# A change to a kernel

A Trainium2 kernel in raw Bass. Each change is traced through the code before it is run; then its result is given, and at the end why.

## The inputs

From the reference program:

~~~python
kernel_name = 'mk_seq_preln_d1_jaxref_r4_f7f46e'
_drawn_inputs = setup_inputs
def setup_inputs(seed: int=0):
    np.random.seed(seed)
    _w = jnp.asarray
    def _L0_attn_setup():
        import jax, jax.numpy as jnp
        import numpy as np
        B, S, D, N = (16, 512, 256, 16)
        key = jax.random.key(seed)
        ks = jax.random.split(key, 8)
        sc = lambda d: 1.0 / np.sqrt(d)
        return {'x': jax.random.normal(ks[0], (B, S, D), jnp.float32), 'WA': jax.random.normal(ks[1], (N, D), jnp.float32) * sc(D), 'WB': jax.random.normal(ks[2], (N, D), jnp.float32) * sc(D), 'WC': jax.random.normal(ks[3], (D, N), jnp.float32) * sc(N), 'WD': jax.random.normal(ks[4], (D, D), jnp.float32) * sc(D), 'bD': jax.random.normal(ks[5], (D,), jnp.float32) * 0.01, 'Wg': jax.random.normal(ks[6], (D, D), jnp.float32) * sc(D), 'bg': jax.random.normal(ks[7], (D,), jnp.float32) * 0.01}
    _L0_attn_in = _L0_attn_setup()
    def _L0_ffn_setup():
        import jax, jax.numpy as jnp
        import numpy as np
        B, S, H = (2, 512, 256)
        E, K, F_EXP, F_SHARED = (16, 2, 128, 256)
        key = jax.random.key(seed)
        ks = jax.random.split(key, 9)
        sc = 1.0 / np.sqrt(H)
        scf = 1.0 / np.sqrt(F_EXP)
        scfs = 1.0 / np.sqrt(F_SHARED)
        return {'x': jax.random.normal(ks[0], (B, S, H), dtype=jnp.float32), 'router_w': jax.random.normal(ks[1], (H, E), dtype=jnp.float32) * sc, 'gate_w': jax.random.normal(ks[2], (E, H, F_EXP), dtype=jnp.float32) * sc, 'up_w': jax.random.normal(ks[3], (E, H, F_EXP), dtype=jnp.float32) * sc, 'down_w': jax.random.normal(ks[4], (E, F_EXP, H), dtype=jnp.float32) * scf, 'shared_gate_w': jax.random.normal(ks[5], (H, F_SHARED), dtype=jnp.float32) * sc, 'shared_up_w': jax.random.normal(ks[6], (H, F_SHARED), dtype=jnp.float32) * sc, 'shared_down_w': jax.random.normal(ks[7], (F_SHARED, H), dtype=jnp.float32) * scfs}
    _L0_ffn_in = _L0_ffn_setup()
    _d = {'L0_attn_x': _L0_attn_in['x'], 'L0_attn_WA': _L0_attn_in['WA'], 'L0_attn_WB': _L0_attn_in['WB'], 'L0_attn_WC': _L0_attn_in['WC'], 'L0_attn_WD': _L0_attn_in['WD'], 'L0_attn_bD': _L0_attn_in['bD'], 'L0_attn_Wg': _L0_attn_in['Wg'], 'L0_attn_bg': _L0_attn_in['bg'], 'L0_ffn_router_w': _L0_ffn_in['router_w'], 'L0_ffn_gate_w': _L0_ffn_in['gate_w'], 'L0_ffn_up_w': _L0_ffn_in['up_w'], 'L0_ffn_down_w': _L0_ffn_in['down_w'], 'L0_ffn_shared_gate_w': _L0_ffn_in['shared_gate_w'], 'L0_ffn_shared_up_w': _L0_ffn_in['shared_up_w'], 'L0_ffn_shared_down_w': _L0_ffn_in['shared_down_w']}
    _x0 = _d['L0_attn_x']
    _d['L0_attn_x'] = jax.random.normal(jax.random.fold_in(jax.random.key(seed), 1), (16, 512, 256), dtype=_x0.dtype)
    del _x0
    return _d
def setup_inputs(seed=0):
    import zlib
    import numpy as np
    out = dict(_drawn_inputs(seed))
    spreads = {}
    factors = {'L0_attn_bD': 7.758, 'L0_attn_bg': 8.0}
    for name, (base, spread) in spreads.items():
        noise = np.random.default_rng([zlib.crc32(name.encode()), seed]).standard_normal(out[name].shape)
        drawn = base * np.exp(spread * noise) if base else spread * noise
        out[name] = jnp.asarray(drawn.astype(out[name].dtype))
    for name, factor in factors.items():
        out[name] = (out[name] * factor).astype(out[name].dtype)
    return out
~~~

## The kernel

This version passes the check below. Parts that the changes do not touch are left out, as marked.

~~~python
from contextlib import ExitStack
import concourse.bass as bass
from concourse import mybir
ALU = mybir.AluOpType
ACT = mybir.ActivationFunctionType
AX_X = mybir.AxisListType.X
F32 = mybir.dt.float32
F32R = mybir.dt.float32r
BF16 = mybir.dt.bfloat16
I32 = mybir.dt.int32
U32 = mybir.dt.uint32
P = 128
EPS = 1e-5
RSQRT_SEED = 1597463007.0
def preln_gated_scan_and_routed_experts(nc, x, wa_t, wb_t, wc_t, wgd_t, bias, router_w, gate_w, up_w, down_w,
                                        shared_gu, shared_down, out):
    B, S, D = x.shape
    N = wa_t.shape[1]
    E = router_w.shape[1]
    F = gate_w.shape[2]
    TOP = 2
    T = B * S
    KC = D // P
    J = S // P
    REGION = T + P
    ROWS = E // 2 * REGION
    HALF = 2 * (-(-(T // P + E - 1) // 8) * 4)
    PAIRS = HALF
    TILES = 2 * PAIRS
    GU = KC * 2 * F
    NOWHERE = 2 ** 30
    W = 16
    SLOTS = 4
    RING = 8
    META0, H2, META1, ROW = D, D + 4, 2 * D + 4, 2 * D + 8
    assert D == KC * P and F == P and D == 2 * F and E == B and E % 2 == 0 and GU == 2 * D and B == 16
    assert HALF <= P and HALF % 8 == 0 and SLOTS * J == 2 * RING
    best_rows = nc.dram_tensor("best_rows", (ROWS, META1), F32, kind="Internal").ap()
# ... lines 39 to 42 left out
    with ExitStack() as ctx:
        def sb(name, shape, dt=F32):
            return ctx.enter_context(nc.sbuf_tensor(name, shape, dt))
        def psum(name, shape, dt=F32):
            return ctx.enter_context(nc.psum_tensor(name, shape, dt))
        def sem(name):
            return ctx.enter_context(nc.semaphore(name))
        ring = sb("ring", [P, SLOTS * J, ROW])
        ident = sb("ident", [P, P])
# ... lines 52 to 55 left out
        ones = sb("ones", [P, P], BF16)
        chosen_sum = sb("chosen_sum", [P, J, TOP, E], BF16)
        slot0 = sb("slot0", [P, 2, J], I32)
        result_row = sb("result_row", [P, J], I32)
        starts = sb("starts", [1, TOP * P], I32)
        weights_at = sb("weights_at", [1, TILES], I32)
        per_expert = sb("per_expert", [P, 4, TOP, E])
        growth = sb("growth", [P, 4, TOP, E])
        grown = sb("grown", [P, 4, TOP, E])
# ... lines 65 to 78 stand in the diff
        xn = sb_a("xn", [P, J, D])
        wab = [sb_a(f"wab{a}", [P, KC, P], F32R) for a in range(2)]
# ... lines 81 to 115 left out
        late = raw_w[:].rearrange("q e w -> q (e w)")
        def staged(b, size, at=0):
# ... lines 118 to 122 left out
        raw_wrt, zeros = staged(5, KC * E), staged(5, S, S)
# ... lines 124 to 132 stand in the diff
        repeated = sb("repeated", [P, TOP * P])
        repeats = sb("repeats", [P, TOP, P], I32)
        target = sb("target", [P, RING, 2], I32)
# ... lines 136 to 140 left out
        misc = psum("misc", [P, 512])
# ... lines 142 to 144 left out
        raw_w_in = sem("raw_w_in")
# ... lines 146 to 155 left out
        raw_down_in = sem("raw_down_in")
        w_hi_ready = sem("w_hi_ready")
        w_lo_ready = sem("w_lo_ready")
        wd_hi_ready = sem("wd_hi_ready")
        wd_lo_ready = sem("wd_lo_ready")
# ... lines 161 to 176 left out
        c_done = sem("c_done")
        c_ready = sem("c_ready")
        xc_ready = sem("xc_ready")
        gated_ready = sem("gated_ready")
        x1_ready = sem("x1_ready")
# ... lines 182 to 195 left out
        slots_ready = sem("slots_ready")
# ... lines 197 to 199 left out
        probs_ready = sem("probs_ready")
# ... lines 201 to 208 left out
        id_ready = sem("id_ready")
        result_row_ready = sem("result_row_ready")
        sent0 = [sem(f"sent0{i}") for i in range(4)]
        sent1 = [sem(f"sent1{i}") for i in range(4)]
        count_done = sem("count_done")
# ... lines 214 to 219 stand in the diff
        bt_done = sem("bt_done")
# ... lines 221 to 238 left out
        def wait_apart(eng, semaphore, value):
            eng.wait_ge(semaphore, value)
            eng.nop(nofuse=True)
        def known(s, least):
            return not isinstance(s, int) or s >= least
# ... lines 244 to 258 left out
        def _(sp):
            def load_x(b, m, n):
                if known(b, SLOTS):
                    wait_apart(sp, xc_ready, 2 * (b - SLOTS) + 2)
                sp.dma_start(xs[:, J * m:J * m + J, :], x_blocks[:, b, :, :]).then_inc(x_in[m], W)
            def load_expert(e):
                gate_up = raw_w[:, bass.ds(e, 1), :].rearrange("q e (c g f) -> q e c g f", c=KC, g=2)[:, 0]
                sp.dma_start(gate_up[:, :, 0, :], gate_w[e].rearrange("(c q) f -> q c f", q=P)).then_inc(raw_w_in, W)
                sp.dma_start(gate_up[:, :, 1, :], up_w[e].rearrange("(c q) f -> q c f", q=P)).then_inc(raw_w_in, W)
                sp.dma_start(raw_down[:, bass.ds(e, 1), :], down_w[e][:, None, :]).then_inc(raw_down_in, W)
# ... lines 269 to 286 left out
            load_x(3, 3, 0)
            def fill(rows, at, end, semaphore):
                regions = rows.rearrange("(g r) d -> r g d", r=REGION)
                nowhere = fill_rows[:, None, at:end].to_broadcast([P, E // 2, end - at])
                sp.dma_start(regions[0:P], nowhere).then_inc(semaphore, W)
                sp.dma_start(regions[REGION - P:REGION], nowhere).then_inc(semaphore, W)
            wait_apart(sp, const_ready, 1)
            fill(second_rows, H2, ROW, filled)
            fill(best_rows, 0, META1, filled)
# ... lines 296 to 307 stand in the diff
                wait_apart(sp, sent0[m], W * J * B // SLOTS)
                if m < SLOTS - 1:
                    wait_apart(sp, sent1[m], W * J * B // SLOTS)
            regs = [sp.alloc_register(f"row_reg{m}") for m in range(8)]
# ... lines 312 to 320 stand in the diff
            def load_sums(q, r, at):
                for h in range(2):
                    sp.dma_start(ring[:, 2 * r + h, 0:D], sums[bass.ds(at[h], P), :]).then_inc(sums_in[r], W)
            for i in range(2):
                at = starts_of(8 * i)
# ... lines 326 to 332 stand in the diff
                    for m in range(4):
                        wait_apart(sp, by_sent[4 * g + m], 2 * W * i)
                        load_best(8 * i + 4 * g + m, 4 * g + m, at[2 * m:2 * m + 2])
            n = HALF // 16
            for g in range(2):
                at = starts_of(P + 8 * g)
                for m in range(4):
                    wait_apart(sp, by_sent[4 * g + m], 2 * W * n)
# ... lines 341 to 355 left out
        def _(pe):
            def transposes(bank, at, src, sem_, n=1):
                for k, s in enumerate(src):
                    last = pe.transpose(bank[:, at + P * k:at + P * k + P], s, ident[:])
                last.then_inc(sem_, n)
            def three_passes(dst, lhs, rhs, depth=KC):
                steps = [(a, b, c) for a, b in PASSES for c in range(depth)]
                for m, (a, b, c) in enumerate(steps):
                    last = pe.matmul(dst, lhs(a, c), rhs(b, c), start=m == 0, stop=m == len(steps) - 1)
# ... lines 365 to 374 left out
            def half(s, m, n):
                f, k = s + 1, s
                front, back, tail = has_front(s), has_back(s), known(s, 1)
                last = isinstance(s, int) and s == B
                last_back = isinstance(s, int) and s == B - 1
# ... lines 380 to 392 left out
                def projected(bank, at, g):
                    two = bank[:].rearrange("q (j d) -> q j d", j=2)
                    pe.matmul(two, ones[:], bias_parts[:, None, at:at + D].to_broadcast([P, 2, D]), start=True, stop=False)
                    for h in range(2):
                        rows = slice((2 * g + h) * P, (2 * g + h + 1) * P)
                        for a, b in PASSES:
                            for c in range(KC):
                                end = pe.matmul(two[:, h], xT[a][:, c, rows], wgd[b][:, c, at:at + D], start=False,
                                                stop=at == 0 and h == 1 and (a, b, c) == (1, 0, KC - 1))
                    return end
                def recurrent(g):
# ... lines 404 to 412 left out
                    for onto, start in ((zv[1], False), (c_bank[g], True)):
                        for h in range(2):
                            at = (2 * g + h) * P
                            end = pe.matmul(onto[:, h * D:(h + 1) * D], state_parts[0:96, at:at + P], wc_parts[0:96, :],
                                            start=start, stop=start or h == 1)
                    end.then_inc(c_done, 1)
                def ranks_of(b):
# ... lines 420 to 425 left out
                    for j in range(J):
                        last = pe.matmul(ranks, ones[:], chosen_sum[:, j:j + 1].to_broadcast([P, J, TOP, E]),
# ... lines 428 to 451 left out
                if front:
# ... lines 453 to 458 left out
                    three_passes(misc[:], lambda a, c: wab[a][:, c, :], lambda b, c: xT[b][:, c, :]).then_inc(ab_done, 1)
# ... lines 460 to 462 left out
                if tail and not last:
# ... lines 464 to 466 left out
                if front:
# ... lines 468 to 473 stand in the diff
                if back:
# ... lines 475 to 479 left out
                if back:
                    pe.wait_ge(h2T_ready, 2 * k + 2)
                    if tail:
# ... lines 483 to 487 left out
                    for j in range(J):
                        for a in range(2):
                            for c in range(KC):
                                end = pe.matmul(misc[:, j * 2 * E:(j + 1) * 2 * E], h2T[a][:, c, j * P:(j + 1) * P],
# ... lines 492 to 508 left out
                if last_back:
                    pe.wait_ge(sum_ready, B)
                    pe.wait_ge(rank_out, B)
                    for j in range(J):
                        end = pe.matmul(misc[:, 0:TOP * E], ones[:], chosen_sum[:, j].rearrange("q k e -> q (k e)"),
                                        start=j == 0, stop=j == J - 1)
                    end.then_inc(count_done, 1)
                if back:
                    shared_up(1)
            pe.wait_ge(const_ready, 1)
# ... lines 519 to 529 stand in the diff
                                 start=True, stop=True)
            last.then_inc(count_done, 1)
            gate_up_w = [w.rearrange("q e w -> q (e w)") for w in (w_hi[:], w_lo[:])]
            down_parts = [w.rearrange("q e d -> q (e d)") for w in (wd_hi[:], wd_lo[:])]
            btr, bgu, bth, bdn = (tr[0], tr[1]), (zv[0], zv[1]), (cb, misc), (gu, dn)
            regs = [pe.alloc_register(f"weight_reg{k}") for k in range(12)]
            def rows_transposed(q, r, n):
                p = r % 2
                pe.wait_ge(rows_in[r], 2 * W * (n + 1))
# ... lines 539 to 542 left out
            def gate_up(q, p, at):
# ... lines 544 to 546 left out
                for h in range(2):
                    last = three_passes(bgu[p][:, h * 2 * F:(h + 1) * 2 * F],
# ... lines 549 to 556 left out
            def down(q, p, at):
# ... lines 558 to 560 left out
                for h in range(2):
                    last = three_passes(bdn[p][:, h * D:(h + 1) * D], lambda a, c: b_innerT[a][:, p, h * P:(h + 1) * P],
                                        lambda b, c: down_parts[b][:, bass.ds(at[h], D)], depth=1)
                last.then_inc(bdn_done, 1)
            def eight_pairs(i, last=False):
                for g in range(2):
# ... lines 567 to 569 left out
                    pe.load(use, weights_at[0:1, bass.ds(16 * i + 8 * g - behind, 8 + behind)])
                    at = [pe.snap(w, min_val=0, max_val=(E - 1) * D) for w in use]
                    for m in range(4):
# ... lines 573 to 575 left out
                        if not (last and r == 7):
                            rows_transposed(q + 1, (r + 1) % 8, i + (r == 7))
# ... lines 578 to 585 stand in the diff
                return at
            pe.wait_ge(tab_ready, 2)
            rows_transposed(0, 0, 0)
            eight_pairs(0)
            with pe.Fori(1, PAIRS // 8 - 1) as i:
                eight_pairs(i)
            at = eight_pairs(PAIRS // 8 - 1, last=True)
# ... lines 593 to 596 left out
        def _(act):
# ... lines 598 to 600 left out
            def turned_out(dst, bank, g, done):
                act.activation(dst[:, :, g * 2 * P:(g + 1) * 2 * P].rearrange("q c (h t) -> q h c t", h=2),
                               bank[:].rearrange("q (h c t) -> q h c t", h=2, c=KC), ACT.Copy).then_inc(done, 1)
            def inner_hi(k, c):
# ... lines 605 to 607 left out
                act.activation(innerT[0][:, c, :], act_s[:, c, :], ACT.Copy).then_inc(innerT_hi, 1)
            def half(s, m, n):
                f, k = s + 1, s
# ... lines 611 to 630 stand in the diff
                        act.wait_ge(x1_ready, 2 * f + g)
                    act.activation(gate_t[:], zv[0][:].rearrange("q (j d) -> q j d", j=2), ACT.Tanh,
                                   scale=0.5).then_inc(gate_ready, 1)
                def c_out(g):
                    act.wait_ge(c_done, 2 * f + g + 1)
                    if known(f, 1) or g:
                        act.wait_ge(x1_ready, 2 * f + g)
                    act.activation(x_c[:], c_bank[g][:].rearrange("q (j d) -> q j d", j=2), ACT.Copy).then_inc(c_ready, 1)
# ... lines 639 to 643 left out
                def h2(j):
                    row = ring[:, J * m + j, :]
                    normalise(row[:, H2:META1], row[:, 0:D], j, h2_ready)
                def states_out(q):
                    act.activation(state_parts[q:q + N, :], states[:], ACT.Copy).then_inc(states_hi, 1)
# ... lines 649 to 651 left out
                if front:
                    act.wait_ge(ab_done, f + 1)
                    if known(f, 1):
# ... lines 655 to 667 stand in the diff
                    if known(f, 1):
                        act.wait_ge(c_done, 2 * f)
# ... lines 670 to 686 left out
                if back:
                    if known(k, 1):
                        act.wait_ge(up_done, 2 * k)
# ... lines 690 to 696 stand in the diff
                if back:
                    silu_out(0)
                if xn_next:
                    act.wait_ge(c_done, 2 * f + 2)
# ... lines 701 to 703 left out
                if back:
                    act.wait_ge(below_ready, 2 * k + 2)
                    if known(k, 1):
                        act.wait_ge(probs_ready, k)
# ... lines 708 to 714 stand in the diff
            wgd_in = raw_wgd.rearrange("q (c n) -> q c n", c=KC)
            act.activation(wgd[0][:, :, 0:D], wgd_in[:, :, 0:D], ACT.Copy).then_inc(attn_hi, 1)
            act.activation(wgd[0][:, :, D:2 * D], wgd_in[:, :, D:2 * D], ACT.Copy, scale=-1.0).then_inc(attn_hi, 1)
            act.activation(wc_hi, raw_wc, ACT.Copy).then_inc(attn_hi, 1)
            act.activation(wc_parts[0:64, :], raw_wc[0:64, :], ACT.Copy).then_inc(attn_hi, 1)
            act.activation(state_parts[:], zeros, ACT.Copy).then_inc(attn_hi, 1)
# ... lines 721 to 763 left out
        def _(dve):
# ... lines 765 to 801 left out
            table_steps = (
# ... lines 803 to 814 left out
                lambda: dve.tensor_tensor(off, tile_no[:].to_broadcast([P, TOP]), tiles_before, ALU.subtract),
                lambda: dve.tensor_tensor(limit, limit, room[:, :, 0], ALU.add),
                lambda: dve.scalar_tensor_tensor(over, off, float(P), limit, ALU.mult, ALU.subtract),
                lambda: dve.scalar_tensor_tensor(off, off, float(P), limit, ALU.mult, ALU.min),
                lambda: dve.scalar_tensor_tensor(off, way, 1.0, off, ALU.add, ALU.mult),
                lambda: dve.tensor_scalar(table_cols[:, 2:4], expert, float(E - 1), float(D), ALU.min, ALU.mult),
                lambda: dve.tensor_tensor(table_cols[:, 0:2], off, first, ALU.add),
                lambda: dve.tensor_scalar(past, expert, float(E), float(P), ALU.is_ge, ALU.mult),
# ... lines 823 to 836 stand in the diff
                                         bank[:].rearrange("q (h c t) -> q h c t", h=2, c=KC),
                                         dst[0][:, :, at].rearrange("q c (h t) -> q h c t", h=2).bitcast(F32), ALU.subtract)
            def half(s, m, n):
                f, k, p = s + 1, s, m % 2
                mf, nf, mt = (m + 1) % 4, n + (m == 3), (m + 3) % 4
                front, back, tail = has_front(s), has_back(s), known(s, 1)
                last = isinstance(s, int) and s == B
                last_back = isinstance(s, int) and s == B - 1
# ... lines 845 to 890 left out
                def count(b):
# ... lines 892 to 907 left out
                def odds_of(b):
                    dve.wait_ge(prob_step, 5 * b + 2)
                    dve.scalar_tensor_tensor(odds[:], under[:], 1.0, odds[:], ALU.add, ALU.mult).then_inc(prob_step, 1)
                def odds_total(b):
                    dve.wait_ge(prob_step, 5 * b + 3)
                    dve.tensor_reduce(odds_sum[:], odds[:, :, 0:E], AX_X, ALU.add).then_inc(prob_step, 1)
                def best_weight(b, r):
                    dve.wait_ge(prob_step, 5 * b + 4)
                    dve.reciprocal(ring[:, J * r:J * r + J, META0 + 1], odds_sum[:]).then_inc(prob_step, 1)
# ... lines 917 to 936 stand in the diff
                    for i in range(NEWTON):
# ... lines 938 to 943 stand in the diff
                    newton_op(s + 2, p, 9)
                if front:
                    dve.wait_ge(decay_ready, f + 1)
                    dve.tensor_tensor_scan(states[:], states[:], misc[32:32 + N, :], 0.0,
# ... lines 948 to 954 stand in the diff
                if front:
# ... lines 956 to 974 stand in the diff
                    places_from_base(k - 1)
                    places_chosen(k - 1)
                if front:
# ... lines 978 to 993 stand in the diff
                        turned_rest(h2T, tr[g], g).then_inc(h2T_ready, 1)
                if front:
                    y_stats(0)
                    y_stats(1)
                    y_means(0)
# ... lines 999 to 1006 stand in the diff
                    dve.tensor_reduce(logits[:], both, AX_X, ALU.add).then_inc(logits_ready, 1)
# ... lines 1008 to 1029 left out
                if back:
# ... lines 1031 to 1033 left out
                    dve.tensor_tensor(chosen[:], expert_of_col[:, None, None, :].to_broadcast([P, J, TOP, E]),
                                      best_at[:, :, 0:TOP][:, :, :, None].to_broadcast([P, J, TOP, E]),
                                      ALU.is_equal).then_inc(chosen_ready, 1)
                if front:
                    if back:
                        dve.wait_ge(h2_ready, J * k + J)
                    if xn_next:
                        dve.wait_ge(xn_ready, J * (s + 3))
# ... lines 1042 to 1050 stand in the diff
                    dve.wait_ge(xT_hi, 2 * (s + 2) + 1)
                    turned_rest(xT, tr[0], 0).then_inc(xT_ready, 1)
# ... lines 1053 to 1065 left out
                if last_back:
                    places(k)
                    count(k)
# ... lines 1069 to 1077 stand in the diff
                    ln1_stats(b, b, 0, j)
                for j in range(J):
# ... lines 1080 to 1103 left out
            dve.tensor_tensor(wab[1][:], raw_wab.rearrange("q (c n) -> q c n", c=KC), wab[0][:].bitcast(F32),
                              ALU.subtract).then_inc(attn_lo, 1)
            wgd_in = raw_wgd.rearrange("q (c n) -> q c n", c=KC)
            dve.tensor_tensor(wgd[1][:, :, 0:D], wgd_in[:, :, 0:D], wgd[0][:, :, 0:D].bitcast(F32),
                              ALU.subtract).then_inc(attn_lo, 1)
            dve.scalar_tensor_tensor(wgd[1][:, :, D:2 * D], wgd_in[:, :, D:2 * D], -1.0, wgd[0][:, :, D:2 * D].bitcast(F32),
                                     ALU.mult, ALU.subtract).then_inc(attn_lo, 1)
            dve.tensor_tensor(wc_parts[64:96, :], raw_wc[64:96, :], wc_hi[64:96, :].bitcast(F32),
                              ALU.subtract).then_inc(attn_lo, 1)
            for g in range(2):
                dve.wait_ge(xT_hi, g + 1)
                turned_rest(xT, tr[g], g).then_inc(xT_ready, 1)
# ... lines 1116 to 1126 stand in the diff
                dve.tensor_tensor(bx[1][:, p, :], tr[p][:], bx[0][:, p, :].bitcast(F32), ALU.subtract).then_inc(bx_lo, 1)
            def inner_rest(q, p):
                dve.wait_ge(bh_hi, q + 1)
                dve.tensor_tensor(b_innerT[1][:, p, :], (cb, misc)[p][:, 0:2 * F], b_innerT[0][:, p, :].bitcast(F32),
                                  ALU.subtract).then_inc(bh_ready, 1)
            def results_out(q, r, n, second):
                dve.wait_ge(bdn_done, q + 1)
# ... lines 1134 to 1140 stand in the diff
                    ins = dve.scalar_tensor_tensor(y[:, r, h, :], (gu, dn)[r % 2][:, h * D:(h + 1) * D], row[:, at:at + 1],
                                                   row[:, 0:D], ALU.mult, ALU.add)
                ins.then_inc(by_ready, 1)
            def pair(q, r, n, second, last=False):
                p = r % 2
                if not last:
# ... lines 1147 to 1153 left out
                dve.tensor_tensor(b_inner[:, p, :].rearrange("q (h f) -> q h f", h=2), gu_bank(p)[:, :, F:2 * F],
# ... lines 1155 to 1161 stand in the diff
            dve.tensor_tensor(repeated[:], repeated[:], zv[0][:, 0:TOP * P], ALU.is_lt).then_inc(repeat_step, 1)
# ... lines 1163 to 1183 left out
        def _(pool):
# ... lines 1185 to 1226 left out
            def half(s, m, n):
                f, k = s + 1, s
                mf, mt = (m + 1) % 4, (m + 3) % 4
                front, back, tail = has_front(s), has_back(s), known(s, 1)
                last = isinstance(s, int) and s == B
                def x_plus_c(g):
                    wait_apart(pool, c_ready, 2 * f + g + 1)
                    pool.tensor_tensor(x_c[:], xs[:, J * mf + 2 * g:J * mf + 2 * g + 2, :], x_c[:],
                                       ALU.add).then_inc(xc_ready, 1)
                def inner_lo(b, c):
                    wait_apart(pool, innerT_hi, 2 * b + c + 1)
                    pool.tensor_tensor(innerT[1][:, c, :], act_s[:, c, :], innerT[0][:, c, :].bitcast(F32),
                                       ALU.subtract).then_inc(innerT_ready, 1)
                def send_second(j):
                    pool.indirect_dma_start(
# ... lines 1242 to 1257 stand in the diff
                if tail:
                    wait_apart(pool, slots_ready, 2 * k)
                    wait_apart(pool, probs_ready, k)
                    wait_apart(pool, id_ready, k)
# ... lines 1262 to 1281 stand in the diff
                    if known(k, 1):
                        wait_apart(pool, result_row_ready, k)
                    pool.tensor_copy(ring[:, J * m:J * m + J, META1].bitcast(I32), result_row[:]).then_inc(id_ready, 1)
                    wait_apart(pool, id_ready, k + 1)
                    pool.tensor_scalar(result_row[:], result_row[:], S, None, ALU.add).then_inc(result_row_ready, 1)
                    wait_apart(pool, under_ready, k + 1)
                    if known(k, 1):
                        wait_apart(pool, probs_ready, k)
# ... lines 1290 to 1349 left out
~~~

## The check

Each version is built for the chip and then run in the instruction-level simulator with its race detector on. The run must end, and the outputs must be finite and agree with the reference within bounds. A version can fail by a data race, a semaphore race, a deadlock, NaN or inf, wrong values, a read of memory that it has not written, or a refusal by the build. The simulator fills memory that was never written with NaN and refuses most reads of bytes that still belong to an earlier tile.

## Change 1, to the kernel above

~~~diff
--- before.py
+++ after.py
@@ -65,14 +65,13 @@
         room = sb("room", [P, TOP, E + 1])
         of_tile = sb("of_tile", [P, 8, TOP])
         table_cols = sb("table_cols", [P, 8])
-        bx = [sb(f"bx{a}", [P, 2, 2 * KC * P], F32R) for a in range(2)]
-        b_innerT = [sb(f"b_innerT{a}", [P, 2, 2 * P], F32R) for a in range(2)]
         wd_hi = sb("wd_hi", [P, E, D], F32R)
         part_a = ctx.enter_context(ExitStack())
         def sb_a(name, shape, dt=F32):
             return part_a.enter_context(nc.sbuf_tensor(name, shape, dt))
         raw_w = sb_a("raw_w", [P, E, GU])
         raw_down = sb_a("raw_down", [P, E, D])
+        first_hi = sb_a("first_hi", [P, E // 2, GU], F32R)
         xs = sb_a("xs", [P, SLOTS * J, D])
         wgd = [sb_a(f"wgd{a}", [P, KC, 2 * D], F32R) for a in range(2)]
         xT = [sb_a(f"xT{a}", [P, KC, S], F32R) for a in range(2)]
@@ -124,9 +123,12 @@
         wc_hi = h2T[0][:, 0, 0:D]
         place_i = act_s[:, 0, 0:2 * J * TOP * E].bitcast(I32).rearrange("q (a w e) -> q a w e", a=2, e=E)
         growth_i = act_s[:, 1, 0:2 * TOP * E].bitcast(I32).rearrange("q (a k e) -> q a k e", a=2, k=TOP)
+        assert E // 2 * GU == SLOTS * J * D
         w_lo = sb("w_lo", [P, E, GU], F32R)
         wd_lo = sb("wd_lo", [P, E, D], F32R)
         w_hi = sb("w_hi", [P, E, GU], F32R)
+        bx = [sb(f"bx{a}", [P, 2, 2 * KC * P], F32R) for a in range(2)]
+        b_innerT = [sb(f"b_innerT{a}", [P, 2, 2 * P], F32R) for a in range(2)]
         y = sb("y", [P, RING, 2, D])
         b_silu = sb("b_silu", [P, 2, 2 * F])
         b_inner = sb("b_inner", [P, 2, 2 * F])
@@ -214,6 +216,7 @@
         tab_step = sem("tab_step")
         tab_ready = sem("tab_ready")
         filled = sem("filled")
+        last_sums_sent = sem("last_sums_sent")
         sums_filled = sem("sums_filled")
         rows_in = [sem(f"rows_in{i}") for i in range(8)]
         sums_in = [sem(f"sums_in{i}") for i in range(8)]
@@ -296,12 +299,13 @@
             wait_apart(sp, attn_lo, 4)
             wait_apart(sp, ffn_lo, 3)
             wait_apart(sp, bias_ready, 3)
-            with sp.Fori(1, B // 4) as i:
+            with sp.Fori(1, 3) as i:
                 for m in range(4):
                     load_x(4 * i + m, m, i)
-                    load_expert(4 * i + m - 4)
-            for e in range(B - 4, B):
-                load_expert(e)
+                    load_expert(8 * i + 2 * m - 8)
+                    load_expert(8 * i + 2 * m - 7)
+            for m in range(4):
+                load_x(B - 4 + m, m, B // 4 - 1)
             fill(sums, 0, D, sums_filled)
             wait_apart(sp, tab_ready, 2)
             for m in range(SLOTS):
@@ -312,9 +316,10 @@
             def starts_of(first):
                 sp.load(regs, starts[0:1, bass.ds(first, 8)])
                 return [sp.snap(r, min_val=0, max_val=ROWS - P) for r in regs]
-            def load_best(q, r, at):
+            def load_best(q, r, at, start=0, end=META1):
                 for h in range(2):
-                    sp.dma_start(ring[:, 2 * r + h, 0:META1], best_rows[bass.ds(at[h], P), :]).then_inc(rows_in[r], W)
+                    sp.dma_start(ring[:, 2 * r + h, start:end], best_rows[bass.ds(at[h], P), start:end]).then_inc(
+                        rows_in[r] if end == META1 else sums_in[r], W)
             def load_second(q, r, at):
                 for h in range(2):
                     sp.dma_start(ring[:, 2 * r + h, H2:ROW], second_rows[bass.ds(at[h], P), :]).then_inc(rows_in[r], W)
@@ -326,7 +331,12 @@
                 for m in range(4):
                     if 4 * i + m == RING - RING // SLOTS:
                         wait_apart(sp, sent1[SLOTS - 1], W * J * B // SLOTS)
-                    load_best(4 * i + m, 4 * i + m, at[2 * m:2 * m + 2])
+                    load_best(4 * i + m, 4 * i + m, at[2 * m:2 * m + 2], start=META0)
+            wait_apart(sp, last_sums_sent, W * J)
+            for i in range(2):
+                at = starts_of(8 * i)
+                for m in range(4):
+                    load_best(4 * i + m, 4 * i + m, at[2 * m:2 * m + 2], end=META0)
             with sp.Fori(1, HALF // 16) as i:
                 for g in range(2):
                     at = starts_of(16 * i + 8 * g)
@@ -468,6 +478,12 @@
                     pe.wait_ge(states_ready, f + 1)
                     pe.wait_ge(states_hi, 2 * f + 2)
                     recurrent(0)
+                if last:
+                    pe.wait_ge(tab_step, 18)
+                    for c in range(4):
+                        end = pe.matmul(misc[0:1, c * P:(c + 1) * P], table_cols[:, c:c + 1], ident[:],
+                                        start=True, stop=True)
+                    end.then_inc(count_done, 1)
                 if tail:
                     for j in range(J):
                         shared_down_of(k - 1, j)
@@ -519,11 +535,6 @@
             front_transposes(0, 0)
             front_transposes(0, 1)
             half_steps(pe, half)
-            pe.wait_ge(tab_step, 18)
-            for c in range(4):
-                last = pe.matmul(misc[0:1, c * P:(c + 1) * P], table_cols[:, c:c + 1], ident[:],
-                                 start=True, stop=True)
-            last.then_inc(count_done, 1)
             pe.wait_ge(tab_step, 22)
             for c in range(4, 8):
                 last = pe.matmul(zv[0][:, (c - 4) * P:(c - 3) * P], table_cols[:, c:c + 1].to_broadcast([P, P]), ident[:],
@@ -578,8 +589,8 @@
                         if known(q, 1):
                             inner_turned(q - 1, (m + 1) % 2)
                         if first and m == 0:
-                            pe.wait_ge(w_lo_ready, E // 2)
-                            pe.wait_ge(wd_lo_ready, E // 4)
+                            pe.wait_ge(w_lo_ready, E // 2 + E // 4)
+                            pe.wait_ge(wd_lo_ready, E // 2 + E // 8)
                         gate_up(q, m % 2, at[here:here + 2])
                         if known(q, 2):
                             down(q - 2, m % 2, at[here - 4:here - 2])
@@ -611,20 +622,26 @@
                 front, back, tail = has_front(s), has_back(s), known(s, 1)
                 last_back = isinstance(s, int) and s == B - 1
                 xn_next = not isinstance(s, int) or s + 2 < B
-                pairs_split = 0
-                def expert_hi(count):
-                    nonlocal pairs_split
-                    if last_back:
-                        for e in range(pairs_split, pairs_split + count):
-                            act.activation(w_hi[:, 2 * e:2 * e + 2, :], raw_w[:, 2 * e:2 * e + 2, :], ACT.Copy).then_inc(
-                                w_hi_ready, 1)
-                        pairs_split += count
+                def expert_hi():
+                    if not known(s, 4) or isinstance(s, int) and s >= B:
+                        return
+                    if not isinstance(s, int):
+                        act.wait_ge(raw_w_in, 2 * W * (s - 3))
+                        act.activation(w_hi[:, bass.ds(s - 4, 1), :], raw_w[:, bass.ds(s - 4, 1), :], ACT.Copy).then_inc(
+                            w_hi_ready, 1)
+                        act.wait_ge(raw_down_in, W * (s - 3))
+                        act.activation(wd_hi[:, bass.ds(s - 4, 1), :], raw_down[:, bass.ds(s - 4, 1), :], ACT.Copy).then_inc(
+                            wd_hi_ready, 1)
+                    else:
+                        e = E // 2 + 2 * (s - B + 4)
+                        act.wait_ge(raw_w_in, 2 * W * E)
+                        act.wait_ge(xc_ready, 2 * s + 2)
+                        act.activation(w_hi[:, e:e + 2, :], raw_w[:, e:e + 2, :], ACT.Copy).then_inc(w_hi_ready, 1)
                 def down_hi():
-                    if isinstance(s, int) and B - 3 <= s < B - 1:
-                        if s == B - 3:
-                            act.wait_ge(raw_down_in, W * E)
-                        for e in range((s - B + 3) * E // 2, (s - B + 4) * E // 2, 4):
-                            act.activation(wd_hi[:, e:e + 4, :], raw_down[:, e:e + 4, :], ACT.Copy).then_inc(wd_hi_ready, 1)
+                    if isinstance(s, int) and B - 4 <= s < B - 2:
+                        e = E // 2 + 4 * (s - B + 4)
+                        act.wait_ge(raw_down_in, W * E)
+                        act.activation(wd_hi[:, e:e + 4, :], raw_down[:, e:e + 4, :], ACT.Copy).then_inc(wd_hi_ready, 1)
                 def gates_out(g):
                     act.wait_ge(z_done, 2 * f + g + 1)
                     if known(f, 1) or g:
@@ -655,13 +672,10 @@
                         act.wait_ge(states_ready, f)
                         act.wait_ge(states_hi, 2 * f)
                     act.activation(states[:], misc[0:N, :], ACT.Tanh).then_inc(decay_ready, 1)
+                if not last_back:
+                    expert_hi()
                 if tail:
                     inner_hi(k - 1, 1)
-                if last_back:
-                    act.wait_ge(raw_w_in, 2 * W * E)
-                    act.wait_ge(c_done, 2 * B)
-                    act.wait_ge(x1_ready, 2 * B)
-                expert_hi(2)
                 if front:
                     gates_out(0)
                     act.wait_ge(scanned, f + 1)
@@ -690,7 +704,8 @@
                     for g in range(2):
                         act.wait_ge(t2_done, 2 * k + g + 1)
                         turned_out(h2T[0], tr[g], g, h2T_hi)
-                expert_hi(4)
+                if last_back:
+                    expert_hi()
                 if front:
                     c_out(1)
                 down_hi()
@@ -708,7 +723,6 @@
                     act.activation(under[:], below[:], ACT.Tanh, scale=0.5).then_inc(under_ready, 1)
                     inner_hi(k, 0)
                     silu_out(1)
-                expert_hi(2)
             act.wait_ge(attn_w_in, W * 9)
             act.wait_ge(stage_zeroed, 4)
             act.activation(wab[0][:], raw_wab.rearrange("q (c n) -> q c n", c=KC), ACT.Copy).then_inc(attn_hi, 1)
@@ -823,14 +837,19 @@
                 lambda: dve.scalar_tensor_tensor(over, over, 0.0, past, ALU.max, ALU.add),
                 lambda: dve.tensor_scalar(table_cols[:, 6:8], way, 1.0, None, ALU.add),
                 lambda: dve.scalar_tensor_tensor(table_cols[:, 4:6], way, (P - 1) / 2, over, ALU.mult, ALU.add))
-            def steps_to_table(s, at, end):
-                if isinstance(s, int) and s == B:
-                    for m in range(at, end):
-                        if m == 0:
-                            dve.wait_ge(count_done, 1)
-                        else:
-                            dve.wait_ge(tab_step, m)
-                        table_steps[m]().then_inc(tab_step, 1)
+            def steps_to_table(at, end):
+                for m in range(at, end):
+                    if m == 0:
+                        dve.wait_ge(count_done, 1)
+                    else:
+                        dve.wait_ge(tab_step, m)
+                    table_steps[m]().then_inc(tab_step, 1)
+            def tables_out():
+                dve.wait_ge(count_done, 2)
+                rows_of = misc[0:1, :].rearrange("q (a k t) -> q a k t", a=2, k=TOP)
+                dve.tensor_copy(starts[:], misc[0:1, 0:TOP * P]).then_inc(tab_ready, 1)
+                dve.tensor_copy(weights_at[:].rearrange("q (k t) -> q k t", k=TOP),
+                                rows_of[:, 1, :, 0:HALF]).then_inc(tab_ready, 1)
             def turned_rest(dst, bank, g):
                 at = slice(g * 2 * P, (g + 1) * 2 * P)
                 return dve.tensor_tensor(dst[1][:, :, at].rearrange("q c (h t) -> q h c t", h=2),
@@ -917,20 +936,27 @@
                 def next_newton(i):
                     if front:
                         newton_op(s + 3, 1 - p, i)
-                def expert_lo(count):
-                    nonlocal pairs_split
-                    for e in range(pairs_split, pairs_split + count):
-                        dve.wait_ge(w_hi_ready, e + 1)
-                        dve.tensor_tensor(w_lo[:, 2 * e:2 * e + 2, :], raw_w[:, 2 * e:2 * e + 2, :],
-                                          w_hi[:, 2 * e:2 * e + 2, :].bitcast(F32), ALU.subtract).then_inc(w_lo_ready, 1)
-                    pairs_split += count
+                def expert_lo():
+                    if not known(s, 4) or isinstance(s, int) and s >= B:
+                        return
+                    if not isinstance(s, int):
+                        dve.wait_ge(w_hi_ready, s - 3)
+                        dve.tensor_tensor(w_lo[:, bass.ds(s - 4, 1), :], raw_w[:, bass.ds(s - 4, 1), :],
+                                          w_hi[:, bass.ds(s - 4, 1), :].bitcast(F32), ALU.subtract).then_inc(w_lo_ready, 1)
+                        dve.wait_ge(wd_hi_ready, s - 3)
+                        dve.tensor_tensor(wd_lo[:, bass.ds(s - 4, 1), :], raw_down[:, bass.ds(s - 4, 1), :],
+                                          wd_hi[:, bass.ds(s - 4, 1), :].bitcast(F32), ALU.subtract).then_inc(wd_lo_ready, 1)
+                    else:
+                        e = E // 2 + 2 * (s - B + 4)
+                        dve.wait_ge(w_hi_ready, s - 3)
+                        dve.tensor_tensor(w_lo[:, e:e + 2, :], raw_w[:, e:e + 2, :], w_hi[:, e:e + 2, :].bitcast(F32),
+                                          ALU.subtract).then_inc(w_lo_ready, 1)
                 def down_lo():
-                    if isinstance(s, int) and B - 3 <= s < B - 1:
-                        for e in range((s - B + 3) * E // 2, (s - B + 4) * E // 2, 4):
-                            dve.wait_ge(wd_hi_ready, e // 4 + 1)
-                            dve.tensor_tensor(wd_lo[:, e:e + 4, :], raw_down[:, e:e + 4, :], wd_hi[:, e:e + 4, :].bitcast(F32),
-                                              ALU.subtract).then_inc(wd_lo_ready, 1)
-                pairs_split = 0
+                    if isinstance(s, int) and B - 4 <= s < B - 2:
+                        e = E // 2 + 4 * (s - B + 4)
+                        dve.wait_ge(wd_hi_ready, s - 3)
+                        dve.tensor_tensor(wd_lo[:, e:e + 4, :], raw_down[:, e:e + 4, :], wd_hi[:, e:e + 4, :].bitcast(F32),
+                                          ALU.subtract).then_inc(wd_lo_ready, 1)
                 if isinstance(s, int) and s == -1:
                     dve.wait_ge(ln1_moments, 2 * J)
                     dve.wait_ge(xn_ready, J)
@@ -938,6 +964,8 @@
                         newton_op(1, 1, i)
                 if back:
                     newton_op(s + 2, p, 8)
+                if last:
+                    tables_out()
                 if tail:
                     gated_inner(k - 1, 1)
                 if back:
@@ -948,7 +976,7 @@
                                            ALU.mult, ALU.add).then_inc(scanned, 1)
                 if back:
                     newton_op(s + 2, p, 10)
-                if tail:
+                if tail and not last:
                     odds_of(k - 1)
                 if back:
                     newton_op(s + 2, p, 11)
@@ -956,19 +984,20 @@
                     dve.wait_ge(states_hi, 2 * f + 1)
                     dve.tensor_tensor(state_parts[32:32 + N, :], states[:], state_parts[0:N, :].bitcast(F32),
                                       ALU.subtract).then_inc(states_ready, 1)
-                if tail:
+                if tail and not last:
                     odds_total(k - 1)
                 stats(0)
                 stats(1)
-                if tail:
+                if tail and not last:
                     best_weight(k - 1, mt)
-                steps_to_table(s, 0, 18)
                 stats(2)
                 stats(3)
                 means(0)
                 means(1)
                 means(2)
                 means(3)
+                if not last_back:
+                    expert_lo()
                 if tail and not last:
                     places(k - 1)
                     count(k - 1)
@@ -978,16 +1007,12 @@
                     y_gated(0)
                 if tail and not last:
                     slots(k - 1, mt)
-                if last_back:
-                    expert_lo(2)
                 if tail:
                     add_shared(0)
                 if front:
                     y_sum(0)
                 if tail:
                     add_shared(1)
-                if last_back:
-                    expert_lo(1)
                 if back:
                     for g in range(2):
                         dve.wait_ge(h2T_hi, 2 * k + g + 1)
@@ -999,8 +1024,7 @@
                     y_means(1)
                 if front:
                     y_gated(1)
-                if last_back:
-                    expert_lo(1)
+                down_lo()
                 if back:
                     dve.wait_ge(router_done, k + 1)
                     both = misc[:, 0:J * 2 * E].rearrange("q (j a e) -> q j e a", a=2, e=E)
@@ -1042,9 +1066,6 @@
                     if stats_next:
                         dve.wait_ge(ln1_moments, J * (s + 3) + J)
                     dve.wait_ge(ln2_moments, J * f + J)
-                down_lo()
-                if last_back:
-                    expert_lo(1)
                 next_newton(0)
                 next_newton(1)
                 if xn_next:
@@ -1069,9 +1090,10 @@
                     places_from_base(k)
                     places_chosen(k)
                     slots(k, m)
-                    expert_lo(2)
-                if last:
-                    steps_to_table(s, 18, 22)
+                    odds_of(k)
+                    odds_total(k)
+                    best_weight(k, m)
+                    steps_to_table(0, 22)
             wait_apart(dve, moments_set, 1)
             def first_stats(b):
                 for j in range(J):
@@ -1116,11 +1138,7 @@
             first_stats(1)
             dve.wait_ge(const_ready, 1)
             half_steps(dve, half)
-            dve.wait_ge(count_done, 2)
-            rows_of = misc[0:1, :].rearrange("q (a k t) -> q a k t", a=2, k=TOP)
-            dve.tensor_copy(starts[:], misc[0:1, 0:TOP * P]).then_inc(tab_ready, 1)
-            dve.tensor_copy(weights_at[:].rearrange("q (k t) -> q k t", k=TOP), rows_of[:, 1, :, 0:HALF]).then_inc(tab_ready, 1)
-            dve.wait_ge(w_hi_ready, E // 2)
+            dve.wait_ge(w_hi_ready, E // 2 + E // 4)
             dve.tensor_tensor(w_lo[:, E - 2:E, :], raw_w[:, E - 2:E, :], w_hi[:, E - 2:E, :].bitcast(F32),
                               ALU.subtract).then_inc(w_lo_ready, 1)
             def rows_rest(p):
@@ -1134,7 +1152,9 @@
                 if known(n, 1):
                     dve.wait_ge(by_sent[r], 2 * W * n)
                 if second:
-                    dve.wait_ge(sums_in[r], 2 * W * (n - HALF // 16 + 1))
+                    dve.wait_ge(sums_in[r], 2 * W * (n - HALF // 16 + 2))
+                elif isinstance(n, int) and n == 0:
+                    dve.wait_ge(sums_in[r], 2 * W)
                 at = (META1 if second else META0) + 1
                 for h in range(2):
                     row = ring[:, 2 * r + h, :]
@@ -1155,7 +1175,7 @@
                                   b_silu[:, p, :].rearrange("q (h f) -> q h f", h=2), ALU.mult).then_inc(binner, 1)
                 if known(q, 2):
                     results_out(q - 2, (r + 6) % 8, n if r >= 2 else n - 1, second)
-            dve.wait_ge(w_lo_ready, E // 2)
+            dve.wait_ge(w_lo_ready, E // 2 + E // 4)
             dve.wait_ge(count_done, 3)
             dve.tensor_scalar(repeated[:], zv[0][:, TOP * P:2 * TOP * P], tile_no[:], None, ALU.mult).then_inc(repeat_step, 1)
             dve.wait_ge(repeat_step, 1)
@@ -1242,16 +1262,25 @@
                         out=second_rows, out_offset=bass.IndirectOffsetOnAxis(
                             ap=ring[:, J * mt + j, META0:META0 + 1].bitcast(I32), axis=0),
                         in_=ring[:, J * mt + j, H2:ROW], in_offset=None).then_inc(sent1[mt], W)
-                def send_best(j):
+                def send_best(j, start=0, end=META1):
                     pool.indirect_dma_start(
                         out=best_rows, out_offset=bass.IndirectOffsetOnAxis(ap=slot0[:, mt % 2, j:j + 1], axis=0),
-                        in_=ring[:, J * mt + j, 0:META1], in_offset=None).then_inc(sent0[mt], W)
+                        in_=ring[:, J * mt + j, start:end], in_offset=None, element_offset=start).then_inc(
+                            sent0[mt] if end == META1 else last_sums_sent, W)
                 def second_weight(b, r):
                     wait_apart(pool, prob_step, 5 * b + 5)
                     pool.tensor_tensor(ring[:, J * r:J * r + J, META1 + 1], odds[:, :, E],
                                        ring[:, J * r:J * r + J, META0 + 1], ALU.mult).then_inc(probs_ready, 1)
+                if last:
+                    second_weight(k - 1, mt)
+                    wait_apart(pool, slots_ready, 2 * k)
+                    wait_apart(pool, id_ready, k)
+                    wait_apart(pool, probs_ready, k)
+                    for j in range(J):
+                        send_best(j, start=META0)
                 if tail:
                     inner_lo(k - 1, 1)
+                if tail and not last:
                     second_weight(k - 1, mt)
                 if front:
                     x_plus_c(0)
@@ -1262,20 +1291,18 @@
                     wait_apart(pool, h2_ready, J * k)
                     if isinstance(s, int) and s == 1:
                         wait_apart(pool, filled, 4 * W)
-                    for j in range(2 if last else J):
+                    for j in range(J):
                         send_second(j)
                 if front:
                     x_plus_c(1)
                 if tail:
+                    sums_of_last = {"end": META0} if last else {}
                     wait_apart(pool, shared_added, 2 * k - 1)
-                    send_best(0)
-                    send_best(1)
+                    send_best(0, **sums_of_last)
+                    send_best(1, **sums_of_last)
                     wait_apart(pool, shared_added, 2 * k)
-                    send_best(2)
-                    send_best(3)
-                if last:
-                    send_second(2)
-                    send_second(3)
+                    send_best(2, **sums_of_last)
+                    send_best(3, **sums_of_last)
                 if back:
                     if known(k, SLOTS):
                         wait_apart(pool, sent1[m], W * J * n)
~~~

### Trace

1. Diff, in order.
   - Buffers: `bx` and `b_innerT` move into the late area; `first_hi` is reserved in part A; an assert is added; semaphore `last_sums_sent` is new.
   - SP: experts load two per `load_x`; `load_best` is split into a metadata part (`rows_in`) and a sums part (`sums_in`).
   - PE: the first table matmuls into `misc` move into half B; the weight wait counts change.
   - ACT: `expert_hi` works on one expert per half for s=4..11, then on pairs; `down_hi` moves to s=12,13.
   - DVE: `expert_lo` and `down_lo` mirror that; batch 15's odds and the table steps move to half 15; `tables_out` moves into half B; the `sums_in` counts change.
   - Pool: `send_best` is split for the last batch, and the last sends are reordered.

2. Overlay. Per partition, `raw_w` is 32768 B, `raw_down` 16384, `first_hi` 16384 and `xs` 16384. Then `w_lo` covers `raw_w`, `wd_lo` covers `raw_down`, `w_hi[0:8]` covers `first_hi` and `w_hi[8:16]` covers `xs`. The assert holds: 8·512 = 4096 = 16·256. `bx` (8192 B) covers `wgd`; `b_innerT` (4096 B) covers `xT[0]`. ACT and DVE fill `bx` from PE transposes that come after every projection in PE order, and matmuls complete in program order, so no projection still reads `wgd`. The part A buffers after `wab` are left out, so the space total cannot be formed.

3. Does `w_hi[8:16]` overwrite a live `xs`? At s=12, e=8 and the pair covers 1024 words, which is exactly `xs` slot 0, batch 12. The wait `act.wait_ge(xc_ready, 2 * s + 2)` is for 26, reached when batch 12's second `x_plus_c` has run. At s=15, e=14 is slot 3 and the wait is for 32, batch 15. That is the same condition under which `load_x` reuses a slot. The Pool reaches these values in half s-1, so there is no cycle.

4. Counts. `w_hi_ready`: 8 single increments plus 4 pairs = 12 = E//2+E//4. `w_lo_ready`: 8 + 3 + the final pair = 12. `wd_hi_ready`: 8 + 2 = 10 = E//2+E//8. At s=12 DVE waits for s-3 = 9, and at s=14 for 11. These agree, given that the register-driven halves are 4..11; the body of `half_steps` is not printed.

5. SP expert loads. Trip i=1: `load_x(4)`, experts 0 and 1; `load_x(5)`, experts 2 and 3; up to 6 and 7. Trip i=2: experts 8 to 15 beside batches 8 to 11. Then batches 12 to 15 follow alone. Every expert is issued once. Within these trips issue is gated only by `wait_apart(sp, xc_ready, 2 * (b - SLOTS) + 2)`; nothing in `load_expert` waits for an earlier expert's data to land.

6. Who meets the new ACT wait? Each expert adds 2·16 to the one semaphore `raw_w_in`, through two DMAs. At s=4 ACT executes `act.wait_ge(raw_w_in, 2 * W * (s - 3))`, a wait for 32, and then reads `raw_w[0]`. Experts 0 and 1 were issued back to back, so four DMAs, worth 64, may be in flight. By s=4 `xc_ready` may also have let experts up to about 9 be issued. So 32 can come from parts of expert 1's or 2's DMAs while gate 0 or up 0 is still landing.

7. Could the one SP queue order these? The Trainium skill's DMA page says completion is not FIFO per issuing engine. It also says that two in-flight DMAs sharing one semaphore let a wait for an earlier one pass on the later one's engine increments; the remedy it names is one semaphore per in-flight slot. No line restores an order here. At s=8 the wait is for 160 with more experts outstanding, which is the same fault. `act.wait_ge(raw_down_in, W * (s - 3))` repeats it with a single DMA per expert: at s=4 it waits for 16 while experts 0 and 1 each contribute 16.

8. Was this present before? The removed code waited for `2 * W * E` = 512 and `W * E` = 256, the full totals, which no subset can meet. The DMA semaphores `x_in[m]`, `sent0[m]` and `rows_in[r]` are split by slot, so their waits name all that was issued on them. The partial waits are new, and they are unsafe by the counting rule.

9. From s=12 on the waits are again the totals 512 and 256, which close those halves. DVE's `expert_lo` follows `w_hi_ready`, incremented by ACT alone, so its own wait is sound; it inherits the weakness about `raw_w`.

10. Half B and tables. In half 15 PE raises `count_done` to 1 after `sum_ready` and `rank_out`; DVE then runs the 22 steps. In half B PE waits for `tab_step` 18 and writes `misc[0:1]`; DVE's `tables_out` waits for `count_done` 2. The printed steps from 18 on use SBUF only. PE's second set still waits for 22 and raises the count to 3. No cycle appears.

11. Batch 15's odds in half 15 need the Pool's work after `under_ready`, which does not need DVE's half B. `best_weight(k, m)` uses m=3, and the Pool in half B uses `mt`=3: the same ring slot. `second_weight` waits for `prob_step` 80.

12. Last sends. `sent0[3]` still totals 256: the metadata sends replace the full ones, and the sums part goes to `last_sums_sent` (64 = W·J). SP reads columns from META0 on while columns 0 to 255 may still be in flight; these columns are disjoint. The sums are read after `wait_apart(sp, last_sums_sent, W * J)`. That read adds 2W to `sums_in[r]`; DVE waits for 2W at n=0, and for 2W·2 at n=5 (HALF=80, so HALF//16=5). `element_offset=start` places the metadata at column 256.

13. Weighing. The aliasing, the counts and the split sends hold on the printed lines; the split scatter is the next riskiest place. The earliest fault is ACT's wait on `raw_w_in` at s=4, which unordered DMA increments can meet in different ways. If the simulator lands the loads in issue order, the values would come out right, but the wait stays ambiguous and the semaphore check should refuse it. The forecast is a semaphore race.

Verdict before the run: it fails with a semaphore race (chance of passing: 30 in 100).

### Result

The version passed the check. It also gave the right result on a Trainium2 chip.

## Why change 1 passed

A near version read memory that it had not written, or went out of bounds:

~~~text
RuntimeError: Attempt to read data for sbuf tensor w_hi (id: 76) accessed memory that's potentially conflicting with
  - w_hi_early (line 71, 
~~~

From that version to this one:

~~~diff
--- before.py
+++ after.py
@@ -72,5 +72,5 @@
         raw_w = sb_a("raw_w", [P, E, GU])
         raw_down = sb_a("raw_down", [P, E, D])
-        w_hi_early = sb_a("w_hi_early", [P, E // 2, GU], F32R)
+        first_hi = sb_a("first_hi", [P, E // 2, GU], F32R)
         xs = sb_a("xs", [P, SLOTS * J, D])
         wgd = [sb_a(f"wgd{a}", [P, KC, 2 * D], F32R) for a in range(2)]
@@ -628,5 +628,5 @@
                     if not isinstance(s, int):
                         act.wait_ge(raw_w_in, 2 * W * (s - 3))
-                        act.activation(w_hi_early[:, bass.ds(s - 4, 1), :], raw_w[:, bass.ds(s - 4, 1), :], ACT.Copy).then_inc(
+                        act.activation(w_hi[:, bass.ds(s - 4, 1), :], raw_w[:, bass.ds(s - 4, 1), :], ACT.Copy).then_inc(
                             w_hi_ready, 1)
                         act.wait_ge(raw_down_in, W * (s - 3))
@@ -943,5 +943,5 @@
                         dve.wait_ge(w_hi_ready, s - 3)
                         dve.tensor_tensor(w_lo[:, bass.ds(s - 4, 1), :], raw_w[:, bass.ds(s - 4, 1), :],
-                                          w_hi_early[:, bass.ds(s - 4, 1), :].bitcast(F32), ALU.subtract).then_inc(w_lo_ready, 1)
+                                          w_hi[:, bass.ds(s - 4, 1), :].bitcast(F32), ALU.subtract).then_inc(w_lo_ready, 1)
                         dve.wait_ge(wd_hi_ready, s - 3)
                         dve.tensor_tensor(wd_lo[:, bass.ds(s - 4, 1), :], raw_down[:, bass.ds(s - 4, 1), :],
~~~

The easiest place to break is `w_hi`, which lies over part A. `first_hi` reserves the 16384 bytes under `w_hi[:, 0:8]`, so that half can be filled while `xs` and `raw_w` are still in use.

The near version wrote those bytes as `w_hi_early`, and its message reports a read of `w_hi` on memory that conflicts with `w_hi_early`. The reader is likely PE, through `gate_up_w`; the message does not name the instruction. Here ACT writes `w_hi[:, bass.ds(s - 4, 1), :]` and DVE reads the same name, so the bytes belong to `w_hi` before the later read. That rule comes from the message. No printed line accesses `first_hi`. `w_hi[:, 8:16]` covers `xs`, and `act.wait_ge(xc_ready, 2 * s + 2)` holds each pair back until its slot is spent.

The partial expert waits hold too. Expert s-4 is issued before `load_x` of batch 5+(s-4)//2, which is at most s+1. Before `expert_hi`, `act.wait_ge(ab_done, f + 1)` requires batch s+1 to have been loaded and projected. The DMA page says a semaphore increment lands only after every earlier write of its SDMA engine, across its queues. So if the x loads use all 16 engines (likely; the layout of `x_blocks` is not printed), that expert has landed.

The trace in hindsight. The forecast was wrong. Steps 6 and 7 went wrong: "No line restores an order here" was assumed from the wait on `raw_w_in` alone. Experts up to 9 can indeed be issued by s=4, but ACT first passes `act.wait_ge(ab_done, f + 1)`. At s=4 that means batch 5, whose `load_x` follows experts 0 and 1 on SP. The page's strongly ordered increment then covers their data, and likewise `raw_down`. At s=8 batch 9 is projected, while expert 4 precedes `load_x(7)`. Step 8's "unsafe by the counting rule" falls with this, and so does step 13's ranking. Step 9's "it inherits the weakness about `raw_w`" falls too: DVE reads `raw_w` only after ACT, which has passed that wait. If the x loads use all 16 engines the bytes read have landed, and the check did not refuse the partial waits.

Step 2 summed the overlay in bytes and never asked under which name `w_hi[:, 0:8]` is written before PE reads it. The printed `act.activation(w_hi[:, bass.ds(s - 4, 1), :]` answers that.

To carry over. When partial waits share one DMA semaphore, look for another wait on the same engine that implies a later DMA of the same queue has landed on all 16 engines. When a buffer is filled early over a reserved area, check that it is written under the name that is read later.
